# A change to a kernel

A Trainium2 kernel in raw Bass. Each change is traced through the code before it is run; then its result is given, and at the end why.

## The inputs

From the reference program:

~~~python
kernel_name = 'mk_prb_d2_jaxref_r8_30dc58'
~~~

The reference program's inputs, by name, type and shape:

~~~text
L0_attn_x: float32 [8, 512, 128]
L0_attn_W_f: float32 [128, 128]
L0_attn_b_f: float32 [128]
L0_attn_W_i: float32 [128, 128]
L0_attn_b_i: float32 [128]
L0_attn_W_h: float32 [128, 128]
L0_attn_b_h: float32 [128]
L0_ffn_kernel: bfloat16 [128, 128]
L0_ffn_input_scale: float32 [1]
L0_ffn_kernel_scale: float32 [1]
L0_ffn_bias: bfloat16 [128]
L1_attn_in_proj_w: float32 [1032, 128]
L1_attn_conv_w: float32 [768, 1, 4]
L1_attn_conv_b: float32 [768]
L1_attn_dt_bias: float32 [4]
L1_attn_A_log: float32 [4]
L1_attn_D: float32 [4]
L1_attn_fc_D_w: float32 [4, 256]
L1_attn_norm_w: float32 [256]
L1_attn_out_proj_w: float32 [128, 256]
L1_ffn_gate_w: float32 [128, 8]
L1_ffn_w1: float32 [8, 128, 256]
L1_ffn_w2: float32 [8, 256, 128]
L1_ffn_w3: float32 [8, 128, 256]
~~~

## The kernel

This version passes the check below. Parts that the changes do not touch are left out, as marked.

~~~python
from contextlib import ExitStack
import numpy as np
import concourse.bass as bass
from concourse import mybir
P = 128
B, S, D = 8, 512, 128
NT = S // P
TILES = B * NT
HEADS, HDIM = 4, 64
INNER = HEADS * HDIM
CT = INNER // P
CONV = INNER + 4 * P
TAPS = 4
E, F = 8, 256
TOP = 2
SLOT_TILES = (B * S * TOP + E * (P - 1)) // P + 1
REGION = B * S // P + 1
IDLE = E * REGION
EPS = 1e-5
CLAMP = 40.0
FP8_MIN = 2.0 ** -6
FP8_MAGIC = 1.5 * 2.0 ** 20
SMALL = 2 * HEADS + E
STEPS = 2 * NT
PAY = D + 4
POOL_SUMS = [3, 7]
DEEP = 8
F32, F32R = mybir.dt.float32, mybir.dt.float32r
BF16, U32, I32 = mybir.dt.bfloat16, mybir.dt.uint32, mybir.dt.int32
ALU, ACT, AX = mybir.AluOpType, mybir.ActivationFunctionType, mybir.AxisListType
XA, XB, BF_, CF_, BB_, CB_ = range(6)
CONV_ORDER = [XA, XB, BF_, BB_, CF_, CB_]
IDENT, AFTER, BEFORE, UPTO, FROM, ONES = range(6)
def shape_constants():
    k = np.arange(P)[:, None]
    j = np.arange(P)[None, :]
    return np.stack([k == j, k > j, k < j, k <= j, k >= j, k + j >= 0], 1).astype(np.float32)
PICKED, RANKED, ROUTED = 14, 16, 23
SCALED = 15
PLAN_PADS, PLANNED = 9, 21
EX_LAST = (SLOT_TILES - 1) // DEEP * DEEP
def unit(u):
    d, k = u % 2, u // 2
    return d, (k if d == 0 else NT - 1 - k), k
def build(nc, x, w_gates, b_gates, w_fp8, s_in, s_w, b_fp8, w_inT, conv_w, conv_b, dt_bias, a_log, d_skip,
          w_fd, norm_w, w_outT, gate_w, w13, w2, consts, iotas, token_ids, spare_ids, slots_d, pairs_d, out):
    with ExitStack() as ctx:
        def sb(name, shape, dt=F32):
            return ctx.enter_context(nc.sbuf_tensor(name, shape, dt))
        def sem(name):
            return ctx.enter_context(nc.semaphore(name))
        bank = [ctx.enter_context(nc.psum_tensor(f"bank{i}", [P, 512], F32)) for i in range(8)]
        conv_ps = bank[0:2]
        seg_ps = bank[2]
        y_ps = bank[3:5]
        state_ps = bank[5]
        tm_ps = [bank[5], bank[2], bank[3], bank[4]]
        l0a_ps, l0b_ps = bank[6], bank[7]
        x_all = sb("x_all", [P, TILES, D])
        logits = sb("logits", [P, TILES, E])
        cst = sb("cst", [P, 6, P])
        ident, ones = cst[:, IDENT, :], cst[:, ONES, :]
        wg = sb("wg", [P, 3, P])
        bg = sb("bg", [P, 3])
        kq = sb("kq", [P, P], BF16)
        ident16 = sb("ident16", [P, P], BF16)
        b8 = sb("b8", [P, 1], BF16)
        scales = sb("scales", [P, 2])
        inv_hi, inv_lo, scale_hi, scale_lo, rest = (sb(n, [P, 2]) for n in ("inv_hi", "inv_lo", "scale_hi", "scale_lo", "rest"))
        sprod = sb("sprod", [P, 1])
        w_in = sb("w_in", [P, INNER + CONV + 2 * HEADS + E])
        wc_hi = sb("wc_hi", [P, TAPS, CONV], F32R)
        wc_lo = sb("wc_lo", [P, TAPS, CONV], F32R)
        wz_hi = sb("wz_hi", [P, INNER], F32R)
        wz_lo = sb("wz_lo", [P, INNER], F32R)
        cb = sb("cb", [P, 6])
        dtb = sb("dtb", [P, 2 * HEADS])
        a_neg = sb("a_neg", [P, 2 * HEADS])
        dcol = sb("dcol", [P, CT])
        wfd = sb("wfd", [P, CT, INNER])
        nw = sb("nw", [P, CT])
        wout = sb("wout", [P, CT, D])
        zero16 = sb("zero16", [P, 512], BF16)
        half_neg = sb("half_neg", [P, NT])
        eps = sb("eps", [P, NT])
        carrier = sb("carrier", [P, 1])
        carrier_p = sb("carrier_p", [P, 1])
        st = sb("st", [P, NT, 6])
        mv = sb("mv", [P, NT, 2])
        vpe = sb("vpe", [P, NT])
        rstd = sb("rstd", [P, NT])
        xn = sb("xn", [P, NT, D])
        xnT = sb("xnT", [P, S])
        work = sb("work", [P, 12 * S])
        pre, cl, ex, lgt = (work[:, n * 3 * S:(n + 1) * 3 * S].rearrange("p (g s) -> p g s", g=3) for n in range(4))
        diff = sb("diff", [P, S])
        cld = sb("cld", [P, S])
        val = diff
        hT = sb("hT", [P, S])
        xq16 = sb("xq16", [P, S], BF16)
        xqs = sb("xqs", [P, S])
        magic = sb("magic", [P, S])
        xqr = sb("xqr", [P, S])
        xq = sb("xq", [P, S], BF16)
        kraw = xq[:, 0:P]
        y16 = sb("y16", [P, S], BF16)
        y16b = sb("y16b", [P, S], BF16)
        uT = sb("uT", [P, TAPS - 1 + S])
        uT_hi = sb("uT_hi", [P, TAPS - 1 + S + 1], F32R)
        uT_lo = sb("uT_lo", [P, TAPS - 1 + S + 1], F32R)
# ... lines 111 to 141 left out
        taps = ws1[:].rearrange("p e f -> p (e f)")[:, 0:TAPS * CONV].rearrange("p (k n) -> p k n", k=TAPS)
        iota = sb("iota", [P, SLOT_TILES])
        xr = sb("xr", [P, NT, PAY])
        rev = sb("rev", [P, E])
# ... lines 146 to 153 left out
        best = sb("best", [P, TOP, TILES])
        weight = sb("weight", [P, TOP, TILES])
        denom = sb("denom", [P, TILES])
        count = sb("count", [P, E])
# ... lines 158 to 200 left out
        xe_in, y_out = ([sem(f"{n}{q}") for q in range(DEEP)] for n in ("xe_in", "y_out"))
        route, plan, gap_exp, rank_mm, total_mm, const_r = (
            sem(n) for n in ("route", "plan", "gap_exp", "rank_mm", "total_mm", "const_r"))
        xeT_mm, xeT_r, row_r, h_mm, sg_r, hid_r, hidT_mm, hidT_r, y_mm, ye_r = (
            sem(n) for n in ("xeT_mm", "xeT_r", "row_r", "h_mm", "sg_r", "hid_r", "hidT_mm", "hidT_r", "y_mm",
# ... lines 206 to 223 left out
        def _(sp):
            def store(b):
                if b in POOL_SUMS:
                    sp.wait_ge(sum_p, 4 * (POOL_SUMS.index(b) + 1))
                else:
                    sp.wait_ge(sum2, NT * (sum(q not in POOL_SUMS for q in range(b)) + 1))
                sp.dma_start(out[b].rearrange("(t p) d -> p t d", p=P),
                             x_all[:, NT * b:NT * b + NT, :]).then_inc(out_st, 16)
            def load_x(b, done):
                sp.dma_start(x_all[:, NT * b:NT * b + NT, :], x[b].rearrange("(t p) d -> p t d", p=P)).then_inc(done, 16)
# ... lines 234 to 245 left out
            sp.dma_start(xr[:, :, D:], token_ids).then_inc(ld_t, 16)
            sp.dma_start(iota[:], iotas).then_inc(ld_t, 16)
            sp.wait_ge(ld_t, 48)
            slot_tiles = slots_d.rearrange("(t p) w -> t p w", p=P)
            sp.dma_start(slot_tiles[IDLE], spare[:]).then_inc(idle_st, 16)
            sp.wait_ge(idle_st, 16)
            sp.wait_ge(plan, PLANNED)
            sp.wait_ge(scattered, 16 * NT * TOP * B)
            sp.wait_ge(padded, 16 * E)
            sp.wait_ge(yd_mm, 8 * (B + 1))
            def load_group(first, free):
                at = nc.values_load_multi_w_load_instructions(
                    tile_d[0:1, bass.ds(first, DEEP)], engines=[mybir.EngineType.SP], min_val=0, max_val=IDLE,
                    skip_runtime_bounds_check_because="it is cut off at IDLE, and no expert has more than its region")[1]
                for n in range(DEEP):
                    if free:
                        sp.wait_ge(xeT_mm, first + n - DEEP + 1)
                        sp.wait_ge(row_r, first + n - DEEP + 1)
                    sp.dma_start(xe[:, n, :], slot_tiles[bass.ds(at[n], 1)].rearrange("a p w -> p (a w)")).then_inc(xe_in[n], 16)
# ... lines 265 to 276 left out
        def _(pe):
            def l0_transpose(b):
                pe.wait_ge(xn_r, 4 * b + 4)
                if not (isinstance(b, int) and b == 0):
                    pe.wait_ge(uh_r, b)
                for j in range(NT):
                    mm = nc.tensor.transpose(l0a_ps[:, j * P:(j + 1) * P], xn[:, j, :], ident)
                mm.then_inc(tr1, 1)
            def l0_gates(b, g):
                pe.wait_ge(xnT_r, b + 1)
                ps = (l0b_ps, l0a_ps, l0b_ps)[g]
                if g == 0 and not (isinstance(b, int) and b == 0):
                    pe.wait_ge(route, ROUTED * (b - 1) + RANKED)
                if g == 2:
                    pe.wait_ge(pre_r, 3 * b + 1)
                nc.tensor.matmul(ps[:], wg[:, g, :], xnT[:], start=True, stop=True).then_inc(pre_mm, 1)
            def l0_ffn(b):
                pe.wait_ge(pre_r, 3 * b + 2)
                pe.wait_ge(q_p, 2 * b + 2)
                if isinstance(b, int) and b == 0:
                    pe.wait_ge(prep_p, 5)
                nc.tensor.matmul(l0a_ps[:], kq[:], xq[:], start=True, stop=True).then_inc(ffn_mm, 1)
            def l0_back(b):
                pe.wait_ge(pre_r, 3 * b + 3)
                pe.wait_ge(h_r, b + 1)
                pe.wait_ge(yb_r, b + 1)
                if isinstance(b, int) and b == 0:
                    pe.wait_ge(prep_m, 1)
                for j in range(NT):
# ... lines 306 to 309 left out
            def l0_u(b):
                pe.wait_ge(y_r, b + 1)
                pe.wait_ge(xn2_r, 4 * b + 4)
                for j in range(NT):
                    mm = nc.tensor.transpose(l0a_ps[:, j * P:(j + 1) * P], xr[:, j, 0:D], ident)
                mm.then_inc(tr2, 1)
            def l0_logits(b):
                if isinstance(b, int) and b == 0:
                    pe.wait_ge(ld_b, 16 * len(loads_b))
                pe.wait_ge(uT_r, b + 1)
                pe.wait_ge(x1_r, b + 1)
                for j in range(NT):
                    mm = nc.tensor.matmul(l0b_ps[:, j * SMALL:(j + 1) * SMALL], uT[:, 3 + j * P:3 + (j + 1) * P],
                                          w_in[:, INNER + CONV:], start=True, stop=True)
                mm.then_inc(lg_mm, 1)
            def mx_conv(b, n):
# ... lines 326 to 340 left out
                for part, (w, u) in enumerate(((hi, uT_hi), (lo, uT_hi), (hi, uT_lo))):
                    if part == 2 and n == 0:
                        pe.wait_ge(ul_r, b)
                    for k, one in enumerate(w):
                        mm = nc.tensor.matmul(ps[:], one, u[:, first + k:first + k + S],
                                              start=(part == 0 and k == 0), stop=(part == 2 and k == len(w) - 1))
                mm.then_inc(cv_mm, 1)
            def mx_timemajor(b, n):
                pe.wait_ge(cv_r, 8 * b + 4)
                pe.wait_ge(*((ms_r, b), (acc_r, 4 * b), (sk_r, 2 * b + 1), (sk_r, 2 * b + 2))[n])
                for q in range(4):
                    if n < 2:
                        c = 2 * n + q // 2
                        src = xs[:, q % 2, 1 + c * P:1 + (c + 1) * P]
                    else:
                        src = bc[:, 2 * (n - 2), q * P:(q + 1) * P]
                    mm = nc.tensor.transpose(tm_ps[n][:, q * P:(q + 1) * P], src, ident)
                mm.then_inc(tm_mm, 1)
            def mx_gram(b, d):
                pe.wait_ge(cv_r, 8 * b + 6)
                pe.wait_ge(tm_r, 4 * b + 3 + d)
                ps = (bank[3], bank[4])[d]
                for c in range(NT):
                    mm = nc.tensor.matmul(ps[:, c * P:(c + 1) * P], bc[:, 2 * d, c * P:(c + 1) * P],
                                          bc[:, 2 * d + 1, c * P:(c + 1) * P], start=True, stop=True)
                mm.then_inc(g_mm, 1)
            def mx_sums(b):
                pe.wait_ge(dt_v, 7 * b + 5)
                pe.wait_ge(st_r, 6 * b)
                for n, mask in enumerate((UPTO, FROM, ONES, ONES, AFTER, BEFORE)):
                    d = n % 2
                    mm = nc.tensor.matmul(state_ps[:, n * 16:(n + 1) * 16], cst[:, mask, :],
                                          adt[:, :, d * HEADS:(d + 1) * HEADS], start=True, stop=True)
                mm.then_inc(ea_mm, 1)
            def mx_skip(b, ct):
                pe.wait_ge(yt_r, 8 * b - 1 + ct)
                if ct == 0:
                    pe.wait_ge(cv_r, 8 * b + 2)
                for k in range(CT):
                    mm = nc.tensor.matmul((bank[3], bank[4])[ct][:], wfd[:, k, ct * P:(ct + 1) * P], xs[:, k, 1:S + 1],
                                          start=(k == 0), stop=(k == CT - 1))
                mm.then_inc(fd_mm, 1)
            def mx_clear(b, ct):
                pe.wait_ge(cv_r, 8 * b + 7 + ct)
                nc.tensor.matmul(conv_ps[ct][:], zero16[:, 0:P], zero16[:], start=True, stop=False, skip_group_check=True)
# ... lines 386 to 413 left out
            def mx_state(b, u):
                d, c, k = unit(u)
                pe.wait_ge(xdd_r, 2 * b + d + 1)
                if u >= 1:
                    pe.wait_ge(st_r, 6 * b + u)
                nc.tensor.matmul(state_ps[:, (u % 2) * INNER:(u % 2 + 1) * INNER],
                                 btm[:, d, c, :], xdd[:, d, c - d, :],
                                 start=True, stop=True).then_inc(st_mm, 1)
            def mx_shift(b, u):
# ... lines 423 to 430 left out
                mm.then_inc(sh_mm, 1)
            def mx_project(b, nxt):
                if nxt is not None:
                    pe.wait_ge(ea_r, b + 2)
                pe.wait_ge(sq_r, 2 * b + 2)
# ... lines 436 to 446 left out
                mm.then_inc(pj_mm, 1)
            def mixer(b, nxt):
                def l0(f, *a):
                    if nxt is not None:
                        f(nxt, *a)
                for n in range(2, 8):
                    mx_conv(b, n)
# ... lines 454 to 461 left out
                    if n == 4:
                        mx_timemajor(b, 0)
                        mx_timemajor(b, 1)
                    if n == 5 and nxt is None:
                        route_totals()
                    if n == 6:
# ... lines 468 to 488 left out
                mx_shift(b, STEPS - 1)
                if nxt is not None:
                    l0_logits(nxt)
                    mx_head(b + 1)
                mx_project(b, nxt)
            def mx_head(b):
                mx_conv(b, 0)
                mx_sums(b)
                mx_conv(b, 1)
            def layer0(b):
                l0_transpose(b)
                for g in range(3):
                    l0_gates(b, g)
                l0_ffn(b)
                l0_back(b)
                l0_u(b)
                l0_logits(b)
# ... lines 506 to 516 left out
            def route_totals():
                pe.wait_ge(route, ROUTED * B)
                nc.tensor.matmul(l0b_ps[:, 0:E], ones, cum[:], start=True, stop=True).then_inc(total_mm, 1)
            def ex_transpose(i, n, first):
                pe.wait_ge(xe_in[n], (i - n) // DEEP * 16 + 16)
                if not first:
                    pe.wait_ge(xeT_r, i - 1)
                nc.tensor.transpose(bank[n % 2][:, 0:P], xe[:, n, 0:D], ident).then_inc(xeT_mm, 1)
            def tile_experts(first, count=DEEP + 8):
                return nc.values_load_multi_w_load_instructions(
                    tile_e[0:1, bass.ds(first, count)], engines=[mybir.EngineType.PE], min_val=0, max_val=E - 1,
                    skip_runtime_bounds_check_because="it counts the experts that have begun, of E, less one; 0 has")[1]
            def ex_hidden(i, n, first, e):
                pe.wait_ge(xeT_r, i + 1)
                if not first:
                    pe.wait_ge(hid_r, i - 1)
                nc.tensor.matmul(bank[2 + n % 2][:], xeT[:, n % 2, :],
                                 ws1[:, bass.ds(e, 1), :].rearrange("p a f -> p (a f)"),
                                 start=True, stop=True).then_inc(h_mm, 1)
            def ex_hiddenT(i, n, first):
                pe.wait_ge(hid_r, i + 1)
                if not first:
                    pe.wait_ge(hidT_r, i - 1)
                for f in range(CT):
                    mm = nc.tensor.transpose(bank[4 + n % 2][:, f * P:(f + 1) * P], hid[:, n % 2, f * P:(f + 1) * P], ident)
                mm.then_inc(hidT_mm, 1)
# ... lines 543 to 551 left out
            def ex_step(i, n, e_hidden, e_out):
                known = isinstance(i, int)
                if not known or i + 1 < SLOT_TILES:
                    ex_transpose(i + 1, (n + 1) % DEEP, known and i < 1)
                if not known or 0 <= i - 2 < SLOT_TILES:
                    ex_hiddenT(i - 2, (n - 2) % DEEP, known and i - 2 < 2)
                if not known or i - 3 >= 0:
                    ex_out(i - 3, (n - 3) % DEEP, known and i - 3 < 2, e_out)
                if not known or i < SLOT_TILES:
                    ex_hidden(i, n, known and i < 2, e_hidden)
            def experts():
                pe.wait_ge(acc_r, NT * (B + 1))
                pe.wait_ge(yg_r, 2 * (B + 1))
                pe.wait_ge(ms_r, B + 1)
                pe.wait_ge(ld_w, 32)
                pe.wait_ge(plan, PLANNED)
                ex_transpose(0, 0, True)
                e = tile_experts(0)
# ... lines 570 to 589 left out
        def _(v):
            def norm_stats(b, half):
# ... lines 592 to 594 left out
                for j in range(NT):
                    v.bn_stats(st[:, j, :], x_all[:, bass.ds(b * NT + j, 1), :]).then_inc(bst, 1)
                if half == 1 or not (isinstance(b, int) and b == 0):
                    v.wait_ge(rs, 2 * b + half)
                v.wait_ge(bst, 8 * b + 4 * half + 4)
# ... lines 600 to 602 left out
            def norm_apply(b, half):
                v.wait_ge(rs, 2 * b + half + 1)
                if not (isinstance(b, int) and b == 0):
                    if half == 1:
                        v.wait_ge(tr2, b)
# ... lines 608 to 614 left out
            def l0_clamps(b):
                v.wait_ge(pre_r, 3 * b + 2)
                v.tensor_scalar(cl[:, 0:2, :], pre[:, 0:2, :], CLAMP, None, ALU.min).then_inc(cl_r, 1)
                v.wait_ge(pre_r, 3 * b + 3)
                v.tensor_scalar(cl[:, 2, :], pre[:, 2, :], 0.0, None, ALU.min).then_inc(cl_r, 1)
            def l0_quantise(b):
                v.wait_ge(xnT_r, b + 1)
                if not (isinstance(b, int) and b == 0):
                    v.wait_ge(q_p, 2 * b)
                v.tensor_copy(xq16[:], xnT[:]).then_inc(q_v, 1)
# ... lines 625 to 633 left out
            def l0_softplus(b):
                v.wait_ge(ln_r, b + 1)
                v.tensor_tensor(ex[:, 0:2, :], pre[:, 0:2, :], ex[:, 0:2, :], ALU.max).then_inc(sp_r, 1)
                v.wait_ge(sp_r, b + 1)
                v.tensor_tensor(diff[:], ex[:, 0, :], ex[:, 1, :], ALU.subtract).then_inc(df_r, 1)
                v.wait_ge(df_r, b + 1)
                v.tensor_scalar(cld[:], diff[:], CLAMP, None, ALU.min).then_inc(cd_r, 1)
            def l0_gatelogs(b):
                v.wait_ge(ld_r, b + 1)
                v.tensor_tensor(lgt[:, 0, :], diff[:], cld[:], ALU.max).then_inc(spd_r, 1)
                v.wait_ge(spd_r, b + 1)
                v.tensor_tensor(lgt[:, 1, :], lgt[:, 0, :], diff[:], ALU.subtract).then_inc(li_r, 1)
# ... lines 646 to 654 left out
            def l0_residual(b):
                v.wait_ge(trh, b + 1)
                rows = x_all[:, bass.ds(b * NT, NT), :]
                v.tensor_tensor(rows, rows, l0b_ps[:].rearrange("p (t d) -> p t d", t=NT), ALU.add).then_inc(x1_r, 1)
            def l0_rest(b):
                v.wait_ge(uT_r, b + 1)
                v.wait_ge(uh_r, b + 1)
                if not (isinstance(b, int) and b == 0):
                    v.wait_ge(cv_mm, 8 * b + 8)
                v.tensor_tensor(uT_lo[:, TAPS - 1:TAPS - 1 + S], uT[:, TAPS - 1:],
                                uT_hi[:, TAPS - 1:TAPS - 1 + S].bitcast(F32), ALU.subtract).then_inc(ul_r, 1)
            def l0_logits(b):
                v.wait_ge(lg_mm, b + 1)
                v.tensor_copy(logits[:, bass.ds(b * NT, NT), :],
                              l0b_ps[:, 0:NT * SMALL].rearrange("p (t e) -> p t e", t=NT)[:, :, 2 * HEADS:]
                              ).then_inc(lg_r, 1)
# ... lines 671 to 684 left out
            def mx_inputs(b, d):
                v.wait_ge(tm_r, 4 * b + 2)
                v.wait_ge(dt_v, 7 * b + 5)
                v.tensor_tensor(xdt[:, d, :, :].rearrange("p c (h q) -> p c h q", h=HEADS),
                                xtm[:].rearrange("p c (h q) -> p c h q", h=HEADS),
                                dt[:, :, d * HEADS:(d + 1) * HEADS].unsqueeze(3).to_broadcast([P, NT, HEADS, HDIM]),
                                ALU.mult).then_inc(xdt_r, 1)
            def mx_mask(b, d):
                v.wait_ge(g_mm, 2 * b + d + 1)
                v.tensor_tensor(gm[:, d, :, :], (bank[3], bank[4])[d][:].rearrange("p (c l) -> p c l", c=NT),
                                cst[:, (UPTO, FROM)[d], :].unsqueeze(1).to_broadcast([P, NT, P]),
                                ALU.mult).then_inc(gm_r, 1)
            def mx_skip(b, ct):
                v.wait_ge(fd_mm, 2 * b + ct + 1)
                v.scalar_tensor_tensor(skip[:, ct, :], (bank[3], bank[4])[ct][:], dcol[:, ct:ct + 1],
                                       xs[:, ct, 1:S + 1], ALU.add, ALU.mult).then_inc(sk_r, 1)
            def mx_decay(b, u):
                d, c, k = unit(u)
                v.wait_ge(dec_r, 8 * b + u + 1)
                v.wait_ge(gm_r, 2 * b + 2)
                v.tensor_tensor(mm_[:, u % 2, :, :], dec[:, u % 2, :, :],
                                gm[:, d, c, :].unsqueeze(1).to_broadcast([P, HEADS, P]), ALU.mult).then_inc(m_r, 1)
            def mx_decayed(b, d):
                v.wait_ge(ea_r, b + 1)
                v.wait_ge(xdt_r, 2 * b + d + 1)
                v.wait_ge(nbs_r, 2 * b + 2)
                v.tensor_tensor(xdd[:, d, :, :].rearrange("p c (h q) -> p c h q", h=HEADS),
                                xdt[:, d, d:d + NT - 1, :].rearrange("p c (h q) -> p c h q", h=HEADS),
                                ea[:, 4 + d, d:d + NT - 1, :].unsqueeze(3).to_broadcast([P, NT - 1, HEADS, HDIM]),
                                ALU.mult).then_inc(xdd_r, 1)
            def mx_output(b, u):
                d, c, k = unit(u)
                ps = y_ps[u % 2]
                v.wait_ge(yd_mm, 8 * b + u + 1)
                if u >= 2:
                    v.wait_ge(sh_mm, 8 * b + u - 1)
                if k == 0:
                    v.tensor_copy(yt[:, u % 2, :], ps[:, INNER:]).then_inc(yt_r, 1)
                    return
                v.wait_ge(yt_r, 8 * b + u)
                v.tensor_tensor(yo[:].rearrange("p (h q) -> p h q", h=HEADS),
                                ps[:, 0:INNER].rearrange("p (h q) -> p h q", h=HEADS),
                                ea[:, d, c, :].unsqueeze(2).to_broadcast([P, HEADS, HDIM]), ALU.mult).then_inc(yo_r, 1)
                v.wait_ge(yo_r, 6 * b + u - 1)
                v.tensor_tensor(yt[:, u % 2, :], yo[:], ps[:, INNER:], ALU.add).then_inc(yt_r, 1)
            def mx_state(b, u):
                d, c, k = unit(u)
                half = state_ps[:, (u % 2) * INNER:(u % 2 + 1) * INNER]
                if k == 0:
                    v.wait_ge(st_mm, 6 * b + u + 1)
                    v.tensor_copy(state[:, d, :], half).then_inc(st_r, 1)
                    return
                v.wait_ge(st_mm, 6 * b + u + 1)
                v.wait_ge(stp_r, 4 * b + u - 1)
                v.tensor_tensor(state[:, d, :], stt_[:, d, :], half, ALU.add).then_inc(st_r, 1)
            def mx_neighbours(b, ct):
                v.wait_ge(nb_r, 2 * b + ct + 1)
                v.wait_ge(sk_r, 2 * b + ct + 1)
                v.scalar_tensor_tensor(skip[:, ct, :], nb[:, ct, :], dcol[:, ct:ct + 1], skip[:, ct, :],
                                       ALU.mult, ALU.add).then_inc(nbs_r, 1)
            def mx_gate(b):
                v.wait_ge(nbs_r, 2 * b + 2)
                v.wait_ge(sh_mm, 8 * b + 8)
                for ct in range(CT):
                    v.tensor_tensor(skip[:, ct, :], skip[:, ct, :], conv_ps[ct][:], ALU.add).then_inc(ya_r, 1)
                for ct in range(CT):
                    v.wait_ge(ya_r, 2 * b + ct + 1)
                    v.tensor_tensor(yg[:, ct, :], skip[:, ct, :], zs[:, ct, :], ALU.mult).then_inc(yg_r, 1)
            def mx_finish(b):
                v.wait_ge(ms_mm, b + 1)
                v.tensor_scalar(ms[:], state_ps[:, 0:NT], 1.0 / INNER, EPS, ALU.mult, ALU.add).then_inc(ms_r, 1)
                v.wait_ge(rms_r, b + 1)
                v.wait_ge(pj_mm, b + 1)
                for j in range(NT):
                    row = x_all[:, bass.ds((b - 1) * NT + j, 1), :].rearrange("p a d -> p (a d)")
                    v.scalar_tensor_tensor(row, seg_ps[:, j * P:(j + 1) * P], rms[:, j:j + 1], row,
                                           ALU.mult, ALU.add).then_inc(acc_r, 1)
            def mixer(b, nxt):
                def l0(f, *a):
                    if nxt is not None:
                        f(nxt, *a)
                l0(norm_stats, 0)
                l0(norm_apply, 0)
                route_picks(b)
                mx_skip(b, 0)
                mx_skip(b, 1)
                route_slots(b)
                l0(l0_quantise)
                mx_inputs(b, 0)
                mx_inputs(b, 1)
                mx_neighbours(b, 0)
                mx_neighbours(b, 1)
                mx_decayed(b, 0)
                mx_decayed(b, 1)
                l0(l0_clamps)
                if nxt is None:
                    make_plan()
                mx_mask(b, 0)
                mx_mask(b, 1)
                for u in range(STEPS):
                    if u == 0:
                        mx_decay(b, 0)
                    if u + 1 < STEPS:
                        mx_decay(b, u + 1)
                    mx_output(b, u)
                    if u < STEPS - 2:
                        mx_state(b, u)
                    if u == 0:
                        l0(l0_softplus)
                    if u == 1:
                        l0(l0_gatelogs)
                    if u == 2:
                        l0(l0_recur)
                    if u == 4:
                        l0(l0_residual)
                        l0(norm_stats, 1)
                    if u == 5:
                        l0(norm_apply, 1)
                l0(l0_rest)
                mx_gate(b)
                if nxt is not None:
                    mx_dt(b + 1)
                    l0_logits(nxt)
                mx_finish(b)
            def over_e(x):
                return x.unsqueeze(2).to_broadcast([P, x.shape[1], E])
            def over_t(x, n):
                return x.unsqueeze(1).to_broadcast([P, n, E])
            def then(done, before, ins):
                before[0] = before[0] + 1
                ins.then_inc(done, 1)
                v.wait_ge(done, before[0])
            def route_picks(b):
                at = [ROUTED * (b - 1)]
                r0 = (b - 1) * NT
                v.wait_ge(lg_r, b)
                for k in range(TOP):
                    src = logits[:, bass.ds(r0, NT), :] if k == 0 else pos[:]
                    top = best[:, k, bass.ds(r0, NT)]
                    then(route, at, v.tensor_reduce(top, src, AX.X, ALU.max))
                    then(route, at, v.tensor_tensor(oh[:], src, over_e(top), ALU.is_equal))
                    then(route, at, v.tensor_tensor(score[:], oh[:], over_t(rev[:], NT), ALU.mult))
                    then(route, at, v.tensor_reduce(low[:, k, :], score[:], AX.X, ALU.max))
                    then(route, at, v.tensor_tensor(picks[k][:], over_t(rev[:], NT), over_e(low[:, k, :]), ALU.is_equal))
                    if k == 0:
                        then(route, at, v.tensor_scalar(score[:], picks[0][:], -3.0e38, None, ALU.mult))
                        then(route, at, v.tensor_tensor(pos[:], score[:], logits[:, bass.ds(r0, NT), :], ALU.add))
                then(route, at, v.tensor_tensor(both[:], picks[0][:], picks[1][:], ALU.add))
                then(route, at, v.tensor_reduce(picked[:], both[:].rearrange("p t e -> p e t"), AX.X, ALU.add))
            def route_slots(b):
                at = [ROUTED * (b - 1) + PICKED]
                v.wait_ge(rank_mm, b)
                then(route, at, v.tensor_tensor(cum[:], cum[:], picked[:], ALU.add))
                then(route, at, v.tensor_tensor(pos[:], l0b_ps[:, 0:NT * E].rearrange("p (t e) -> p t e", e=E),
                                                over_t(region[:], NT), ALU.add))
                for k in range(TOP):
                    then(route, at, v.tensor_tensor(score[:], picks[k][:], pos[:], ALU.mult))
                    then(route, at, v.tensor_reduce(posf[:, k, :], score[:], AX.X, ALU.add))
                then(route, at, v.tensor_copy(slot[:], posf[:]))
                then(route, at, v.tensor_scalar(xr[:, :, D], xr[:, :, D], float(TOP * S), None, ALU.add))
                then(route, at, v.tensor_copy(xr[:, :, D + 1], low[:, 0, :]))
            def make_plan():
                at = [0]
                tiles = iota[:]
                v.wait_ge(total_mm, 1)
                then(plan, at, v.tensor_tensor(weight[:, 1, :], best[:, 1, :], best[:, 0, :], ALU.subtract))
                then(plan, at, v.tensor_copy(count[:], l0b_ps[:, 0:E]))
                then(plan, at, v.tensor_scalar(count_i[:], count[:], float(P - 1), None, ALU.add))
                then(plan, at, v.tensor_scalar(count_i[:], count_i[:], 7, None, ALU.arith_shift_right))
                then(plan, at, v.tensor_copy(need[:], count_i[:]))
                then(plan, at, v.tensor_tensor_scan(upto_e[:], cst[:, ONES, 0:E], need[:], 0.0, ALU.mult, ALU.add))
                then(plan, at, v.tensor_tensor(base[:], upto_e[:], need[:], ALU.subtract))
                then(plan, at, v.tensor_tensor(pad_at[:], count[:], region[:], ALU.add))
                then(plan, at, v.tensor_scalar(pad_slot[:], pad_at[:], spare[:, D:D + 1], -float(B * S * TOP),
                                               ALU.add, ALU.add))
                assert at[0] == PLAN_PADS
                then(plan, at, v.tensor_tensor(begun, over_t(base[:], SLOT_TILES), over_e(tiles), ALU.is_le))
                then(plan, at, v.tensor_reduce(tile_sum, begun, AX.X, ALU.add))
                then(plan, at, v.tensor_scalar(tile_e[:], tile_sum, -1.0, None, ALU.add))
                then(plan, at, v.tensor_scalar(tile_rev[:], tile_sum, -1.0, float(E + 1), ALU.mult, ALU.add))
                then(plan, at, v.tensor_tensor(begun_base, begun, over_t(base[:], SLOT_TILES), ALU.mult))
                then(plan, at, v.tensor_reduce(tile_base, begun_base, AX.X, ALU.max))
                then(plan, at, v.tensor_tensor(tile_at, tiles, tile_base, ALU.subtract))
                then(plan, at, v.scalar_tensor_tensor(tile_at, tile_sum, float(REGION), tile_at, ALU.mult, ALU.add))
                then(plan, at, v.tensor_scalar(tile_at, tile_at, -float(REGION), None, ALU.add))
                then(plan, at, v.tensor_scalar(tile_idle, tiles, upto_e[:, E - 1:E], float(IDLE), ALU.is_ge, ALU.mult))
                then(plan, at, v.tensor_tensor(tile_at, tile_at, tile_idle, ALU.add))
                then(plan, at, v.tensor_scalar(tile_d[:], tile_at, float(IDLE), None, ALU.min))
                assert at[0] == PLANNED
            def pick_weights():
                at = [PLANNED]
                v.wait_ge(gap_exp, 1)
                then(plan, at, v.tensor_scalar(denom[:], weight[:, 1, :], 1.0, None, ALU.add))
                then(plan, at, v.reciprocal(weight[:, 0, :], denom[:]))
                then(plan, at, v.tensor_tensor(weight[:, 1, :], weight[:, 1, :], weight[:, 0, :], ALU.mult))
            def ex_product(i, n, first):
                v.wait_ge(sg_r, i + 1)
                if not first:
                    v.wait_ge(hidT_mm, i - 1)
                v.tensor_tensor(hid[:, n % 2, :], sg[:, n % 2, :], bank[2 + n % 2][:, F:], ALU.mult).then_inc(hid_r, 1)
            def ex_rows(i, n, first):
                v.wait_ge(xe_in[n], (i - n) // DEEP * 16 + 16)
                if not first:
                    v.wait_ge(y_out[n], (i - n) // DEEP * 16)
                v.scalar_tensor_tensor(to_row[:, n, :], xe[:, n, D + 1:D + 2], tile_rev[:, bass.ds(i, 1)],
                                       xe[:, n, D:D + 1], ALU.not_equal, ALU.add).then_inc(row_r, 1)
            def ex_result(i, n, first):
                v.wait_ge(y_mm, i + 1)
                if not first:
                    v.wait_ge(y_out[n], (i - n) // DEEP * 16)
                v.tensor_copy(ye[:, n, :], bank[6 + n % 2][:, 0:D]).then_inc(ye_r, 1)
            def ex_step(i, n):
                known = isinstance(i, int)
                if not known or i < SLOT_TILES:
                    ex_rows(i, n, known and i < DEEP)
                if not known or i >= 3:
                    ex_result(i - 3, (n - 3) % DEEP, known and i - 3 < DEEP)
                if not known or i < SLOT_TILES:
                    ex_product(i, n, known and i < 2)
            def experts():
                for i in range(DEEP + 3):
                    ex_step(i, i % DEEP)
                with v.Fori(1, EX_LAST // DEEP) as group:
                    for n in range(3, DEEP + 3):
                        ex_step(group * DEEP + n, n % DEEP)
                for i in range(EX_LAST + 3, SLOT_TILES + 3):
                    ex_step(i, i % DEEP)
            def combine():
                for n, b in enumerate(q for q in range(B) if q not in POOL_SUMS):
                    v.wait_ge(pair_in[b], 16)
                    for k, done in enumerate((sum1, sum2)):
                        if k == 1:
                            v.wait_ge(sum1, NT * (n + 1))
                        for j in range(NT):
                            t = b * NT + j
                            v.scalar_tensor_tensor(x_all[:, t, :], pair[b][:, j, k, :], weight[:, k, t:t + 1],
                                                   x_all[:, t, :], ALU.mult, ALU.add).then_inc(done, 1)
            def prep_fp8():
                v.wait_ge(ld_a, 16 * len(loads_a))
                v.tensor_tensor(sprod[:], scales[:, 0:1], scales[:, 1:2], ALU.mult).then_inc(prep_v, 1)
                v.tensor_scalar(bg[:, 0:2], bg[:, 0:2], -1.0, None, ALU.mult).then_inc(prep_v, 1)
                at = [2]
                v.wait_ge(prep_v, 2)
                then(prep_v, at, v.reciprocal(inv_lo[:], scales[:]))
                then(prep_v, at, v.tensor_scalar(inv_hi[:].bitcast(U32), inv_lo[:].bitcast(U32), 0xFFFFF000, None,
                                                 ALU.bitwise_and))
                then(prep_v, at, v.tensor_scalar(scale_hi[:].bitcast(U32), scales[:].bitcast(U32), 0xFFFFF000, None,
                                                 ALU.bitwise_and))
                then(prep_v, at, v.tensor_tensor(scale_lo[:], scales[:], scale_hi[:], ALU.subtract))
                then(prep_v, at, v.tensor_tensor(scale_hi[:], scale_hi[:], inv_hi[:], ALU.mult))
                then(prep_v, at, v.tensor_tensor(scale_lo[:], scale_lo[:], inv_hi[:], ALU.mult))
                then(prep_v, at, v.tensor_scalar(rest[:], scale_hi[:], -1.0, 1.0, ALU.mult, ALU.add))
                then(prep_v, at, v.tensor_tensor(rest[:], rest[:], scale_lo[:], ALU.subtract))
# ... lines 938 to 942 left out
                then(prep_v, at, v.tensor_scalar(magic[:, 0:P], magic[:, 0:P], FP8_MIN, FP8_MAGIC, ALU.max, ALU.mult))
                assert at[0] == SCALED
            def prep_mixer():
                v.wait_ge(ld_b, 16 * len(loads_b))
# ... lines 947 to 972 left out
            v.wait_ge(ld_t, 48)
            v.tensor_scalar(rev[:], iota[:, 0:E], -1.0, float(E), ALU.mult, ALU.add).then_inc(const_r, 1)
            v.tensor_scalar(region[:], iota[:, 0:E], float(REGION * P), None, ALU.mult).then_inc(const_r, 1)
            v.wait_ge(const_r, 2)
            v.wait_ge(ld_x, 16 * (B - 1))
# ... lines 978 to 985 left out
        def _(s):
            act = nc.scalar.activation
            def l0_xnT(b):
                s.wait_ge(tr1, b + 1)
                if not (isinstance(b, int) and b == 0):
                    s.wait_ge(pre_mm, 3 * b)
                    s.wait_ge(q_v, 5 * b)
                act(xnT[:], l0a_ps[:], ACT.Copy).then_inc(xnT_r, 1)
            def l0_pre(b, g):
                s.wait_ge(pre_mm, 3 * b + g + 1)
                if g == 0 and not (isinstance(b, int) and b == 0):
                    s.wait_ge(g_r, b)
                act(pre[:, g, :], (l0b_ps, l0a_ps, l0b_ps)[g][:], ACT.Identity, bias=bg[:, g:g + 1],
                    scale=(1.0 if g == 2 else -1.0)).then_inc(pre_r, 1)
            def l0_exp1(b):
                s.wait_ge(cl_r, 2 * b + 2)
                act(ex, cl, ACT.Exp).then_inc(ex_r, 1)
                s.wait_ge(ex_r, b + 1)
                act(ex, ex, ACT.Ln, bias=1.0).then_inc(ln_r, 1)
            def l0_exp2(b):
                s.wait_ge(cd_r, b + 1)
                act(cld[:], cld[:], ACT.Exp).then_inc(ed_r, 1)
                s.wait_ge(ed_r, b + 1)
                act(cld[:], cld[:], ACT.Ln, bias=1.0).then_inc(ld_r, 1)
            def l0_exp3(b):
                s.wait_ge(li_r, b + 1)
                s.wait_ge(lh_r, b + 1)
                act(lgt, lgt, ACT.Exp, scale=-1.0).then_inc(gt_r, 1)
            def l0_y(b):
                s.wait_ge(ffn_mm, b + 1)
                if not (isinstance(b, int) and b == 0):
                    s.wait_ge(yb_r, b)
                act(y16[:], l0a_ps[:], ACT.Identity, bias=0.0, scale=sprod[:, 0:1]).then_inc(y_r, 1)
            def l0_uT(b):
                s.wait_ge(tr2, b + 1)
                if not (isinstance(b, int) and b == 0):
                    s.wait_ge(cv_mm, 8 * b + 8)
                    s.wait_ge(lg_mm, b)
                act(uT[:, TAPS - 1:], l0a_ps[:], ACT.Copy).then_inc(uT_r, 1)
                if not (isinstance(b, int) and b == 0):
                    s.wait_ge(ul_r, b)
                act(uT_hi[:, TAPS - 1:TAPS - 1 + S], l0a_ps[:], ACT.Copy).then_inc(uh_r, 1)
            def mx_dt(b):
                s.wait_ge(dt_v, 7 * b + 2)
                act(dtc[:], dtc[:], ACT.Exp).then_inc(dt_s, 1)
                s.wait_ge(dt_s, 2 * b + 1)
                act(dtc[:], dtc[:], ACT.Ln, bias=1.0).then_inc(dt_s, 1)
            def mx_conv(b, n):
                s.wait_ge(cv_mm, 8 * b + n + 1)
                if n == 0:
                    s.wait_ge(sk_r, 2 * b)
                    s.wait_ge(nb_r, 2 * b)
                if n == 2:
                    s.wait_ge(yd_mm, 8 * b)
                if n == 6:
                    s.wait_ge(yg_r, 2 * b)
                ps = conv_ps[n % 2]
                if n >= 6:
                    act(zs[:, n - 6, :], ps[:], ACT.Silu).then_inc(cv_r, 1)
                    return
                q = CONV_ORDER[n]
                dst = xs[:, q, 1:S + 1] if q < CT else bc[:, q - CT, :]
                act(dst, ps[:], ACT.Silu, bias=cb[:, q:q + 1]).then_inc(cv_r, 1)
            def mx_timemajor(b, n):
                s.wait_ge(tm_mm, 4 * b + n + 1)
                if n == 0:
                    s.wait_ge(xdt_r, 2 * b)
                dst = xtm[:, 2 * n:2 * n + 2, :] if n < 2 else btm[:, n - 2, :, :]
                act(dst.rearrange("p c n -> p (c n)"), tm_ps[n][:], ACT.Copy).then_inc(tm_r, 1)
            def mx_sums(b):
                s.wait_ge(ea_mm, b + 1)
                s.wait_ge(yo_r, 6 * b)
                s.wait_ge(stp_r, 4 * b)
                act(ea[:].rearrange("p a c h -> p (a c h)"), state_ps[:, 0:96], ACT.Exp).then_inc(ea_r, 1)
            def mx_decay(b, u):
                s.wait_ge(seg_mm, 8 * b + u + 1)
                if u >= 2:
                    s.wait_ge(m_r, 8 * b + u - 1)
                act(dec[:, u % 2, :, :].rearrange("p h l -> p (h l)"), seg_ps[:], ACT.Exp).then_inc(dec_r, 1)
            def mx_squares(b, ct):
                s.wait_ge(yg_r, 2 * b + ct + 1)
                act(skip[:, ct, :], yg[:, ct, :], ACT.Square).then_inc(sq_r, 1)
            def mixer(b, nxt):
                def l0(f, *a):
                    if nxt is not None:
                        f(nxt, *a)
                for n in range(2, 8):
                    mx_conv(b, n)
                    if n == 3:
                        l0(l0_xnT)
                    if n in (4, 5, 6):
                        l0(l0_pre, n - 4)
                    if n == 4:
                        mx_timemajor(b, 0)
                        mx_timemajor(b, 1)
                    if n == 6:
                        mx_timemajor(b, 2)
                        mx_timemajor(b, 3)
                nc.scalar.preload_act_table_set("natural_log_exp_and_others")
                if nxt is None:
                    s.wait_ge(plan, 1)
                    act(weight[:, 1, :], weight[:, 1, :], ACT.Exp).then_inc(gap_exp, 1)
                for u in range(STEPS):
                    mx_decay(b, u)
                    if u == 0:
                        l0(l0_exp1)
                    if u == 2:
                        l0(l0_exp2)
                        l0(l0_y)
                    if u == 3:
                        l0(l0_exp3)
                l0(l0_uT)
                mx_squares(b, 0)
                mx_squares(b, 1)
                if nxt is not None:
                    mx_head(b + 1)
            def mx_head(b):
                mx_dt(b)
                mx_sums(b)
                mx_conv(b, 0)
                mx_conv(b, 1)
            def ex_step(i, n):
                known = isinstance(i, int)
                if not known or i + 1 < SLOT_TILES:
                    ex_xT(i + 1, (n + 1) % DEEP, known and i + 1 < 2)
                if not known or i >= 2:
                    s.wait_ge(hidT_mm, i - 1)
                    if not known or i >= 4:
                        s.wait_ge(y_mm, i - 3)
                    act(hidT[:, n % 2, :], bank[4 + n % 2][:, 0:F], ACT.Copy).then_inc(hidT_r, 1)
                if not known or i < SLOT_TILES:
                    s.wait_ge(h_mm, i + 1)
                    if not known or i >= 2:
                        s.wait_ge(hid_r, i - 1)
                    act(sg[:, n % 2, :], bank[2 + n % 2][:, 0:F], ACT.Silu).then_inc(sg_r, 1)
            def ex_xT(i, n, first):
                s.wait_ge(xeT_mm, i + 1)
                if not first:
                    s.wait_ge(h_mm, i - 1)
                act(xeT[:, n % 2, :], bank[n % 2][:, 0:P], ACT.Copy).then_inc(xeT_r, 1)
            def experts():
                ex_xT(0, 0, True)
                for i in range(DEEP):
                    ex_step(i, i % DEEP)
                with s.Fori(1, EX_LAST // DEEP) as group:
                    for n in range(DEEP):
                        ex_step(group * DEEP + n, n)
                for i in range(EX_LAST, SLOT_TILES + 2):
                    ex_step(i, i % DEEP)
            nc.scalar.preload_act_table_set("natural_log_exp_and_others")
            s.wait_ge(prep_v, 2)
            l0_xnT(0)
            for g in range(3):
                l0_pre(0, g)
            l0_exp1(0)
            s.wait_ge(ld_b, 16 * len(loads_b))
            act(a_neg[:], a_neg[:], ACT.Exp).then_inc(prep_s, 1)
            s.wait_ge(taps_r, 1)
            act(wc_hi[:], taps, ACT.Copy).then_inc(taps_r, 1)
            l0_exp2(0)
            l0_exp3(0)
            l0_y(0)
            l0_uT(0)
            mx_head(1)
            with s.Fori(1, B) as b:
                mixer(b, b)
            mixer(B, None)
            experts()
        @block.gpsimd
        def _(g):
            def norm_rstd(b, half):
                g.wait_ge(bag, 8 * b + 4 * half + 4)
                g.tensor_tensor(vpe[:], mv[:, :, 1], eps[:], ALU.add).then_inc(var_e, 1)
                g.wait_ge(var_e, 2 * b + half + 1)
                g.tensor_tensor(rstd[:], vpe[:], half_neg[:], ALU.pow).then_inc(rs, 1)
            def l0_round(b):
                g.wait_ge(q_v, 5 * b + 5)
                g.tensor_tensor(xqr[:], xqs[:], magic[:], ALU.add).then_inc(q_p, 1)
                g.wait_ge(q_p, 2 * b + 1)
                if not (isinstance(b, int) and b == 0):
                    g.wait_ge(ffn_mm, b)
                g.tensor_tensor(xq[:], xqr[:], magic[:], ALU.subtract).then_inc(q_p, 1)
            def l0_candidate(b):
                g.wait_ge(ln_r, b + 1)
                if not (isinstance(b, int) and b == 0):
                    g.wait_ge(h_r, b)
                g.tensor_tensor(lgt[:, 2, :], ex[:, 2, :], cl[:, 2, :], ALU.subtract).then_inc(lh_r, 1)
            def combine():
                g.wait_ge(plan, PLANNED + 3)
                for n, b in enumerate(POOL_SUMS):
                    g.wait_ge(pair_in[b], 16)
                    rows = x_all[:, b * NT:(b + 1) * NT, :]
                    for k in range(TOP):
                        g.tensor_tensor(pair[b][:, :, k, :], pair[b][:, :, k, :],
                                        weight[:, k, b * NT:(b + 1) * NT].unsqueeze(2).to_broadcast([P, NT, D]),
                                        ALU.mult).then_inc(sum_p, 1)
                    for k in range(TOP):
# ... lines 1183 to 1195 left out
            def mx_neighbours(b, ct):
                g.wait_ge(cv_r, 8 * b + ct + 1)
                g.wait_ge(nbs_r, 2 * b)
                g.wait_ge(st_mm, 6 * b)
                g.tensor_tensor(nb[:, ct, :], xs[:, ct, 0:S], xs[:, ct, 2:S + 2], ALU.add).then_inc(nb_r, 1)
            def mx_carried(b, u):
                d, c, k = unit(u)
                g.wait_ge(ea_r, b + 1)
                g.wait_ge(st_r, 6 * b + u - 1)
                g.tensor_tensor(stt_[:, d, :].rearrange("p (h q) -> p h q", h=HEADS),
                                state[:, d, :].rearrange("p (h q) -> p h q", h=HEADS),
                                ea[:, 2 + d, c, :].unsqueeze(2).to_broadcast([P, HEADS, HDIM]), ALU.mult).then_inc(stp_r, 1)
            def mx_rms(b):
                g.wait_ge(ms_r, b + 1)
                g.tensor_tensor(rms[:], ms[:], half_neg[:], ALU.pow).then_inc(rms_r, 1)
            def mixer(b, nxt):
                def l0(f, *a):
                    if nxt is not None:
                        f(nxt, *a)
                l0(norm_rstd, 0)
                mx_neighbours(b, 0)
# ... lines 1217 to 1228 left out
                l0(norm_rstd, 1)
                if nxt is None:
                    scatter_padding()
                mx_rms(b)
            def carry(i):
                g.wait_ge(carried, i)
                g.tensor_tensor(carrier_p[:], eps[:, 0:1], eps[:, 0:1], ALU.mult).then_inc(carried, 1)
            def scatter(b, k):
                if k == 0:
                    g.wait_ge(route, ROUTED * b)
                    g.wait_ge(xn2_r, 4 * b)
                    carry(b)
                for j in range(NT):
                    g.indirect_dma_start(slots_d, bass.IndirectOffsetOnAxis(ap=slot[:, k, j:j + 1], axis=0),
                                         xr[:, j, :], None).then_inc(scattered, 16)
            def scatter_padding():
                g.wait_ge(ld_t, 48)
                g.wait_ge(plan, PLAN_PADS)
                for e in range(E):
                    g.indirect_dma_start(slots_d, bass.IndirectOffsetOnAxis(ap=pad_slot[:, e:e + 1], axis=0),
                                         spare[:], None).then_inc(padded, 16)
            def ex_scatter(i, n):
                g.wait_ge(ye_r, i + 1)
                carry(B + i + 1)
                g.indirect_dma_start(pairs_d, bass.IndirectOffsetOnAxis(ap=to_row[:, n, :], axis=0),
                                     ye[:, n, :], None, bounds_check=B * S * TOP - 1,
                                     oob_is_err=False).then_inc(y_out[n], 16)
            def experts():
                with g.Fori(0, SLOT_TILES // DEEP) as group:
                    for n in range(DEEP):
                        ex_scatter(group * DEEP + n, n)
# ... lines 1260 to 1290 left out
def kernel(L0_attn_x, L0_attn_W_f, L0_attn_b_f, L0_attn_W_i, L0_attn_b_i, L0_attn_W_h, L0_attn_b_h, L0_ffn_kernel,
# ... lines 1292 to 1297 left out
    def columns(w):
        return a(w).reshape(-1, P).T
    def rows(w):
        return a(w).reshape(-1, P, a(w).shape[-1]).transpose(1, 0, 2)
# ... lines 1302 to 1326 left out
    aps = {k: nc.dram_tensor(f"in_{k}", v.shape, mybir.dt.from_np(v.dtype), kind="ExternalInput").ap()
           for k, v in ins.items()}
    out = nc.dram_tensor("out", (B, S, D), F32, kind="ExternalOutput").ap()
    slots_d = nc.dram_tensor("slots", ((IDLE + 1) * P, PAY), F32, kind="Internal").ap()
    pairs_d = nc.dram_tensor("pairs", (B * S * TOP + P, D), F32, kind="Internal").ap()
# ... lines 1332 to 1335 left out
~~~

## The check

Each version is built for the chip and then run in the instruction-level simulator with its race detector on. The run must end, and the outputs must be finite and agree with the reference within bounds. A version can fail by a data race, a semaphore race, a deadlock, NaN or inf, wrong values, a read of memory that it has not written, or a refusal by the build. The simulator fills memory that was never written with NaN and refuses most reads of bytes that still belong to an earlier tile.

## Change 1, to the kernel above

~~~diff
--- before.py
+++ after.py
@@ -37,7 +37,7 @@
     return np.stack([k == j, k > j, k < j, k <= j, k >= j, k + j >= 0], 1).astype(np.float32)
 PICKED, RANKED, ROUTED = 14, 16, 23
 SCALED = 15
-PLAN_PADS, PLANNED = 9, 21
+PLAN_PADS, PLAN_EXPERTS, PLANNED = 9, 15, 21
 EX_LAST = (SLOT_TILES - 1) // DEEP * DEEP
 def unit(u):
     d, k = u % 2, u // 2
@@ -777,8 +777,6 @@
                 mx_decayed(b, 0)
                 mx_decayed(b, 1)
                 l0(l0_clamps)
-                if nxt is None:
-                    make_plan()
                 mx_mask(b, 0)
                 mx_mask(b, 1)
                 for u in range(STEPS):
@@ -795,6 +793,8 @@
                         l0(l0_gatelogs)
                     if u == 2:
                         l0(l0_recur)
+                    if nxt is None and u < 3:
+                        (plan_padding, plan_experts, plan_tiles)[u]()
                     if u == 4:
                         l0(l0_residual)
                         l0(norm_stats, 1)
@@ -843,9 +843,8 @@
                 then(route, at, v.tensor_copy(slot[:], posf[:]))
                 then(route, at, v.tensor_scalar(xr[:, :, D], xr[:, :, D], float(TOP * S), None, ALU.add))
                 then(route, at, v.tensor_copy(xr[:, :, D + 1], low[:, 0, :]))
-            def make_plan():
+            def plan_padding():
                 at = [0]
-                tiles = iota[:]
                 v.wait_ge(total_mm, 1)
                 then(plan, at, v.tensor_tensor(weight[:, 1, :], best[:, 1, :], best[:, 0, :], ALU.subtract))
                 then(plan, at, v.tensor_copy(count[:], l0b_ps[:, 0:E]))
@@ -858,12 +857,17 @@
                 then(plan, at, v.tensor_scalar(pad_slot[:], pad_at[:], spare[:, D:D + 1], -float(B * S * TOP),
                                                ALU.add, ALU.add))
                 assert at[0] == PLAN_PADS
+            def plan_experts():
+                at, tiles = [PLAN_PADS], iota[:]
                 then(plan, at, v.tensor_tensor(begun, over_t(base[:], SLOT_TILES), over_e(tiles), ALU.is_le))
                 then(plan, at, v.tensor_reduce(tile_sum, begun, AX.X, ALU.add))
                 then(plan, at, v.tensor_scalar(tile_e[:], tile_sum, -1.0, None, ALU.add))
                 then(plan, at, v.tensor_scalar(tile_rev[:], tile_sum, -1.0, float(E + 1), ALU.mult, ALU.add))
                 then(plan, at, v.tensor_tensor(begun_base, begun, over_t(base[:], SLOT_TILES), ALU.mult))
                 then(plan, at, v.tensor_reduce(tile_base, begun_base, AX.X, ALU.max))
+                assert at[0] == PLAN_EXPERTS
+            def plan_tiles():
+                at, tiles = [PLAN_EXPERTS], iota[:]
                 then(plan, at, v.tensor_tensor(tile_at, tiles, tile_base, ALU.subtract))
                 then(plan, at, v.scalar_tensor_tensor(tile_at, tile_sum, float(REGION), tile_at, ALU.mult, ALU.add))
                 then(plan, at, v.tensor_scalar(tile_at, tile_at, -float(REGION), None, ALU.add))
~~~

### Trace

1. The hunks in the order of the diff.
 - Constants: `PLAN_EXPERTS = 15` is added between `PLAN_PADS = 9` and `PLANNED = 21`.
 - Vector `mixer`: `make_plan()` is removed from between `l0(l0_clamps)` and `mx_mask(b, 0)`.
 - Vector `mixer`: for `nxt is None and u < 3`, `(plan_padding, plan_experts, plan_tiles)[u]()` is called inside the `u` loop, after `mx_output`, `mx_state` and the `l0` calls of that trip.
 - `make_plan` becomes `plan_padding`, with `at = [0]`; the local `tiles` goes away. It touches `weight`, `count`, `count_i`, `need`, `upto_e`, `base`, `pad_at`, `pad_slot`, bank 7 (`l0b_ps`), and semaphores `plan` and `total_mm`.
 - `plan_experts` and `plan_tiles` are opened with `at` starting at 9 and 15; they touch `begun`, the `tile_*` buffers, `iota` and `plan`.

2. Counts of `plan`. `plan_padding` holds these `then` calls: the weight difference, `count`, two `count_i`, `need`, `upto_e`, `base`, `pad_at`, `pad_slot`. That is 9, so `assert at[0] == PLAN_PADS` holds. `plan_experts` holds `begun`, `tile_sum`, `tile_e`, `tile_rev`, `begun_base`, `tile_base`: 6, ending at 15, as asserted. `plan_tiles` holds three `tile_at` steps, `tile_idle`, a `tile_at` sum and `tile_d`: 6, ending at 21 = `PLANNED`. The build-time asserts hold.

3. Names. `tiles` was local to `make_plan`. Is it used in `plan_padding`? Its nine lines use `best`, `l0b_ps`, `count`, `region`, `spare` and others, never `tiles`. The two other functions bind `at, tiles = [...], iota[:]` themselves. The functions are defined below `mixer` in the same engine body, as `make_plan` was, and are looked up when `mixer` is called. This closes. No operand or engine of any of the 21 instructions changes.

4. Does `l0b_ps` still hold the totals when it is read later? The writer is `nc.tensor.matmul(l0b_ps[:, 0:E], ones, cum[:], ...).then_inc(total_mm, 1)`, called at `n == 5 and nxt is None`. Later writers of bank 7 among the printed PE lines are `l0_gates`, `l0_back` (partly left out) and `l0_logits`, all reached through `l0(...)` or under `nxt is not None`, hence absent from `mixer(B, None)`. The experts use `bank[6 + n % 2]` for `y_mm`, but PE `experts` first waits `plan` at `PLANNED`. The read in `plan_padding` is at `plan` 2. The bank is safe.

5. Who else waits on `plan`? Four printed places matter:
 - SP: `sp.wait_ge(plan, PLANNED)`, before the slot loads.
 - Pool: `g.wait_ge(plan, PLAN_PADS)` in `scatter_padding`, and `PLANNED + 3` in `combine`.
 - PE: `pe.wait_ge(plan, PLANNED)` at the start of `experts`.
 - ScalarE: `s.wait_ge(plan, 1)` in `mixer`, followed by `act(weight[:, 1, :], weight[:, 1, :], ACT.Exp).then_inc(gap_exp, 1)`.
 The first three must be placed against the later increments, and the ScalarE wait needs its neighbours on its queue.

6. Pool. `scatter_padding()` comes after `l0(norm_rstd, 1)` at the tail of the Pool `mixer` and before `mx_rms(b)`. It needs `plan` at 9, set at Vector's trip `u == 0`. Vector needs `rms_r` only in `mx_finish`, after the loop. Lines of the Pool `mixer` are left out in between, but nothing printed there needs Vector work behind the plan. PE `experts` and SP likewise come after the mixer. These close, provided that Vector gets to the plan.

7. ScalarE in `mixer(B, None)` with B = 8. The order is: `mx_conv` for n = 2..7 with the time-major copies, `preload_act_table_set`, then `s.wait_ge(plan, 1)`, then the Exp on `weight`, and only then `for u in range(STEPS): mx_decay(b, u)`. The Trainium skill's overview says that each engine has its own instruction stream and that engines meet only through semaphores, and its PSUM page calls ScalarE's and VectorE's queues strict FIFO. The `mx_decay(8, 0)` activation therefore sits behind the wait on `plan`, and so does its `dec_r` increment.

8. Vector in `mixer(8, None)`. After `mx_decayed` and the two `mx_mask` calls, trip `u == 0` begins with `mx_decay(b, 0)`, whose first line is `v.wait_ge(dec_r, 8 * b + u + 1)`, that is 65. Then comes `mx_decay(b, 1)` with `dec_r` at 66, then `mx_output(b, 0)` with `v.wait_ge(yd_mm, 8 * b + u + 1)`, then `mx_state(b, 0)`, and only then `plan_padding`, which raises `plan` from 0 to 1. The first increment of `plan` thus stands behind `dec_r >= 65`.

9. Can `dec_r` reach 65 without ScalarE's `mx_decay(8, 0)`? The only printed increment is `act(dec[:, u % 2, :, :]...).then_inc(dec_r, 1)`, eight per mixer. The printed mixers run b = 1..7 in `s.Fori(1, B)` and then 8. The first waits for 8 * 1 + 1 = 9, so the count must start eight high, by a line left out. After mixers 1..7 it stands at 8 + 56 = 64. The wait for 65 guards the read of `dec[:, 0]` that the eighth mixer's first decay writes, so 64 is the value before that decay. Any higher base would let earlier trips read `dec` before its write. So 65 comes from ScalarE's `mx_decay(8, 0)` alone.

10. Can `plan` reach 1 otherwise? `plan_padding` starts at `at = [0]`, and each `then` increments and waits for its own count. The other printed incrementers, `plan_experts`, `plan_tiles` and `pick_weights` (`at = [PLANNED]`), start from 9, 15 and 21. All are Vector instructions at or after `plan_padding`, so `plan` is 0 when Vector stops at `dec_r`.

11. The cycle: ScalarE waits for `plan >= 1`, Vector's to raise after `mx_decay(8, 0)` and `mx_decay(8, 1)`. Vector waits for `dec_r >= 65`, ScalarE's to raise after `plan >= 1`. In the earlier order, `make_plan()` stood before the `u` loop and depended on `total_mm`, which PE raises at n = 5, so `plan` reached 1 before the first decay was needed. The move behind trip 0 removes that.

12. Remaining places: `weight[:, 1, :]` is still written under `plan` 1 before ScalarE's Exp, and `pick_weights` still waits `gap_exp`; no race arises there. Batches 1 to 7 have `nxt` set, so the plan is not called in them and the loop runs as before.

13. Weighing: counts, names, bank 7 and operand legality close. The fault that remains is the two-engine cycle of step 11, present on every schedule and met in the last mixer before any output of the experts. The run is forecast to stop with ScalarE on `plan` and Vector on `dec_r`, a deadlock.

Verdict before the run: it deadlocks (chance of passing: 2 in 100).

### Result

The version deadlocked.

~~~text
DeadlockException: Deadlock detected!
simulate(): machine quiescent with 14 timeline(s) still parked — deadlock:
  Core 0: DVE waits for ACT, ACT waits for DVE.
  The program has branches, so an instruction said to be still to come may never run.
  Core 0: DVE is stuck at I-2686 (EventSemaphore, just before kernel.py:705): dec_r (Sem164) is 64 and must be >= 65. ACT I-3405 (Activation, kernel.py:1068) would add 1, but comes 1 instruction after I-3403, where ACT is stuck; 7 more instructions would add to it.
  Core 0: ACT is stuck at I-3403 (Activation, kernel.py:1091): plan (Sem213) is 0 and must be >= 1. DVE I-2696 (TensorTensor, kernel.py:849) would add 1, but comes 6 instructions after I-2686, where DVE is stuck; 23 more instr
~~~

## Trying a fix

Step 11 found this cycle: DVE's wait is `dec_r` 64 against 65, and ACT's is `plan` 0 against 1. The cut tail concerns further `plan` increments. ScalarE's Exp must follow its eight decays; `gap_exp` is printed as needed only by `pick_weights`.

~~~diff
--- before.py
+++ after.py
@@ -1087,7 +1087,4 @@
                         mx_timemajor(b, 3)
                 nc.scalar.preload_act_table_set("natural_log_exp_and_others")
-                if nxt is None:
-                    s.wait_ge(plan, 1)
-                    act(weight[:, 1, :], weight[:, 1, :], ACT.Exp).then_inc(gap_exp, 1)
                 for u in range(STEPS):
                     mx_decay(b, u)
@@ -1100,4 +1097,7 @@
                         l0(l0_exp3)
                 l0(l0_uT)
+                if nxt is None:
+                    s.wait_ge(plan, 1)
+                    act(weight[:, 1, :], weight[:, 1, :], ACT.Exp).then_inc(gap_exp, 1)
                 mx_squares(b, 0)
                 mx_squares(b, 1)
~~~

All eight decays now issue before ScalarE waits on `plan`, so Vector can finish trip 0 and raise it. The Exp keeps its guard and its single `gap_exp` increment. Counts do not change. The remaining risk is that `begun` or a `tile_*` view, whose definitions are left out, shares bytes with a buffer used in the `u` loop. That risk is small, so a pass is likely. Chance of passing: 85 in 100.

The patched version passed the check.

The pass confirms that the cycle is gone in the simulator; the patched version was not run on a chip. "ScalarE's Exp must follow its eight decays" asks for too much: on the printed lines Vector's trip 0 needs decays 0 and 1. The patch cures the fault and keeps the three-part plan. The Exp now stands behind all eight decays in ScalarE's stream, though the first two would do. `pick_weights` is not called in Vector's `mixer`; its call is left out. No other printed place needs mending.

## Why change 1 failed

The rule that decides the case is that each engine runs its own in-order stream and meets the others only through semaphores. It comes from the Trainium skill's overview and PSUM page; its hang guide lists unsatisfiable waits as a cause. Before the edit, `make_plan()` stood ahead of Vector's loop, so `plan` rose without any decay of that batch. A chip would hang too (not run).

The trace in hindsight. The deciding steps 7 to 11 hold, step 8 but for the detail named below. The message confirms the base inferred in step 9; "7 more" for `dec_r` fits eight decays, and "23 more" for `plan` fits 21 + 3.

Step 4 is false in "all reached through `l0(...)` or under `nxt is not None`": `layer0` calls `l0_gates(b, g)`, `l0_back(b)` and `l0_logits(b)` directly. Its conclusion for `mixer(B, None)` is unaffected on the printed lines. Step 8 is wrong in a detail that changes nothing: the first line of Vector's `mx_decay` is `d, c, k = unit(u)`, and the `dec_r` wait is its first wait.

Step 6 rested on left-out lines of the Pool mixer, and step 9's base on a left-out line. The first run stopped at the cycle, so it did not settle the bank 7 or Pool steps. The patched version ran to the end with the race detector on and showed no fault there.

To carry over. When a block that raises a semaphore is moved later on one engine, check each engine that waits for it: whatever stands behind that wait in the waiter's stream must not be needed by the moved block's new predecessors.
